# A change to a kernel

A Trainium2 kernel in raw Bass. Each change is traced through the code before it is run; then its result is given, and at the end why.

## The inputs

The reference program's inputs, by name, type and shape:

~~~text
x: float32 [3125, 256]
src: int32 [53125]
dst: int32 [53125]
L0_gnn_W1: float32 [256, 1024]
L0_gnn_b1: float32 [1024]
L0_gnn_g1: float32 [1024]
L0_gnn_beta1: float32 [1024]
L0_gnn_W2: float32 [1024, 512]
L0_gnn_b2: float32 [512]
L0_gnn_g2: float32 [512]
L0_gnn_beta2: float32 [512]
L0_gnn_W3: float32 [512, 256]
L0_gnn_b3: float32 [256]
L0_gnn_g3: float32 [256]
L0_gnn_beta3: float32 [256]
L0_mix_w_qkv: float32 [768, 256, 5]
L0_mix_bn_gamma: float32 [768]
L0_mix_bn_beta: float32 [768]
L0_mix_w_dw: float32 [768, 1, 5]
L0_mix_w_pw: float32 [768, 32, 1]
L0_mix_w_res: float32 [256, 512, 1]
L0_mix_b_res: float32 [256]
L0_ffn_attention_mask: float32 [8, 1, 1, 128]
L0_ffn_wr: float32 [256, 1]
L0_ffn_br: float32 [1]
L0_ffn_w1: float32 [256, 1024]
L0_ffn_b1: float32 [1024]
L0_ffn_w2: float32 [1024, 256]
L0_ffn_b2: float32 [256]
~~~

## The kernel

This version passes the check below. Parts that the changes do not touch are left out, as marked.

~~~python
from contextlib import ExitStack
import numpy as np
import concourse.bass as bass
from concourse import mybir
F32 = mybir.dt.float32
F16 = mybir.dt.float16
BF16 = mybir.dt.bfloat16
I32 = mybir.dt.int32
ALU = mybir.AluOpType
ACT = mybir.ActivationFunctionType
AX = mybir.AxisListType.X
N = 3125
E = 53125
P = 125
T = N // P
G = 5
D = 256
D1, D2, D3 = 1024, 512, 256
CW = G * P + 1
CH = CW // 2
NC = T // G
EC = 512
ER = -(-E // EC)
EQ = 4
HALO = 40
EW = EC + 2 * HALO
# ... lines 27 to 34 stand in the diff
PADE = NWIN * HALO + 4 * HALO
HUGE = 3e38
SHIFTS = 10
ROUNDS_EQ = HALO // SHIFTS
EQW = EC + HALO
EPS = 1e-5
F16_TOP = 32000.0
X_SCALE = 2048.0
BALL = float(np.float32(1.0 - 1e-5))
RMAX = float(np.arctanh(np.float64(np.float32(1.0 - 1e-5))))
# ... lines 45 to 50 stand in the diff
CHUNKS = (3, 4, 4, 2)
ROW = D + 3
AT_ROOT, AT_MEAN, AT_W = D, D + 1, D + 2
# ... lines 54 to 62 left out
FANNED = P // 16 * 16
PARTS_OF_ROWS = ((0, FANNED), (FANNED, P))
# ... lines 65 to 82 stand in the diff
class Steps:
    def __init__(self, eng, sem):
        self.eng, self.sem, self.base, self.k = eng, sem, 0, 0
    def did(self, ins):
        ins.then_inc(self.sem, 1)
        self.k += 1
    def settle(self):
        self.eng.wait_ge(self.sem, self.base + self.k)
# ... lines 91 to 96 left out
def free(ap, offset, dims):
    return bass.AP(ap.tensor, ap.offset + offset, [list(ap.ap[0])] + [list(d) for d in dims])
# ... lines 99 to 101 left out
def _build(ctx, nc, a, out, scratch):
    counts_dram, w_dram = scratch["counts"], scratch["w"]
    def sb(name, shape, dt):
        return ctx.enter_context(nc.sbuf_tensor(name, shape, dt))
    sems = {}
    def sem(name):
        if name not in sems:
            sems[name] = ctx.enter_context(nc.semaphore(name))
        return sems[name]
    def milestone(name):
        if name in PE_MILESTONES:
            return sem("pe_milestones")
        return sem("act_milestones" if name in ACT_MILESTONES else "dve_milestones")
# ... lines 115 to 117 left out
    big = sb("big", [128, 12800], F32)
# ... lines 119 to 121 left out
    wm = sb("wm", [128, 3328], F32)
    scr = sb("scr", [128, 15328], F32)
    ident = sb("ident", [128, 128], F32)
# ... lines 125 to 131 stand in the diff
        o = at[region]
        at[region] = o + n
        assert at[region] <= t.shape[1], (region, at[region])
        return t[:, o:o + n]
    x_rows = rows[:P, :].rearrange("p (t d) -> p t d", t=T)
    x2 = rows[:P, :].bitcast(F16).rearrange("p (t h d) -> p t h d", t=T, h=2)
# ... lines 138 to 143 stand in the diff
    h2in = big[:P, :].bitcast(F16).rearrange("p (t h d) -> p t h d", t=T, h=2)
    xn2 = big[:P, 0:T * ROW].rearrange("p (t d) -> p t d", t=T)
# ... lines 146 to 155 left out
    f2 = wb[:, 0:2048].rearrange("p (k n) -> p k n", k=8)
    f1s = wa[:, :].bitcast(F16).rearrange("p (c h n) -> p c h n", c=4, h=2)
# ... lines 158 to 163 stand in the diff
    g3r, be3r = wm[:P, 1792:2048], wm[:P, 2048:2304]
    fb2r, wrr = wm[:P, 2304:2560], wm[:P, 2560:2816]
    fb2r_slots = wm[:SL, 2304:2560]
    sT = take("scr", NT * CW).rearrange("p (m c) -> p m c", m=NT)
    veps = take("scr", CW)
    tdiv = take("scr", CW)
# ... lines 170 to 175 stand in the diff
    chosen = gram[:, 1, :].rearrange("p (h n) -> p h n", h=2)
    wdp, wdt, wds = (acc[:ER, s * EW:(s + 1) * EW] for s in range(3))
    at_edges = at["scr"]
    esrc_i = take("scr", EW)[:ER].bitcast(I32)
    edst_i = take("scr", EW)[:ER].bitcast(I32)
    esrc = take("scr", EW)[:ER]
    ekey = take("scr", EW)[:ER]
    edp = take("scr", EW)[:ER]
    edt = take("scr", EW)[:ER]
    wkey = take("scr", EW)[:ER]
    fwd = take("scr", EC)[:ER]
    bwd = take("scr", EC)[:ER]
# ... lines 188 to 190 left out
    evalue = late.bitcast(F16)
# ... lines 192 to 195 left out
    alike = [scr[:ER, s * SHIFTS * EQW // 2:(s + 1) * SHIFTS * EQW // 2].bitcast(F16).rearrange(
# ... lines 197 to 241 left out
    for _, k in SEARCH:
# ... lines 243 to 262 left out
    def c_(n):
        return take("col", n)
# ... lines 265 to 273 left out
    bng, bnb, bns, bnt, wdw, tmp6 = (c_(NT) for _ in range(6))
    zcol = c_(2)
# ... lines 276 to 280 left out
    ss1 = c_(4)
    bound = c_(8)
# ... lines 283 to 288 stand in the diff
    g_scale, g_back, hid_back, out_back = (c_(1) for _ in range(4))
    ocol, oroot = c_(G)[:P], c_(G)[:P]
    n4, f4 = (col[:P, T * n:T * n + T] for n in (1, 2))
    flagf, flagi = c_(1), c_(1).bitcast(I32)
# ... lines 293 to 316 left out
    xpoly, z_scale, z_shift = wv, y_scale, y_back
    wpieces = [(wa[:, c * 512:(c + 1) * 512], w1s[:, c]) for c in range(4)]
# ... lines 319 to 324 stand in the diff
        return psum[:, 5:7, 0:4 * P]
    def pair(i, p=128):
# ... lines 327 to 334 left out
    def turned_home(c, n, hx, j=None):
# ... lines 336 to 344 left out
    edt16 = acc[:ER, o + T:o + T + EC // 2].bitcast(BF16)
    edp16 = acc[:ER, (T - G) * D + CW + 3 * P:(T - G) * D + CW + 3 * P + EC // 2].bitcast(BF16)
    wtemp = [acc[:, o + T:o + T + 256].bitcast(F16),
             acc[:, (T - G) * D + CW + 3 * P:(T - G) * D + CW + 3 * P + 256].bitcast(F16)]
    umax_row = [acc[0:1, o:o + CW] for o in ((T - G) * D, (T - 2 * G) * D)]
    def quarter(j, width):
# ... lines 351 to 360 stand in the diff
    ROW_BUFFERS = 4 * NC
    def row_buffer(t):
        c, k, n = t % ROW_BUFFERS // 4, t % 4 // 2, t % 2
        return zT[:P, k, c * CW + n * D:c * CW + (n + 1) * D]
    def piece_buffer(c):
        if c < 2:
            return wtemp[c]
        if c < W1_PIECES:
            return spare[:, 128 + 256 * (c - 2):384 + 256 * (c - 2)].bitcast(F16)
# ... lines 370 to 377 left out
    def _(sp):
        def load(dst, src, name):
            sp.dma_start(dst, src).then_inc(sem(name), 16)
        def load_rows(dst, src, name):
            for lo, hi in PARTS_OF_ROWS:
                sp.dma_start(dst[lo:hi], src[lo:hi]).then_inc(sem(name), 16)
# ... lines 384 to 408 left out
        far = sp.value_load(flagi[0:1, 0:1], min_val=0, max_val=1)
# ... lines 410 to 490 left out
    def _(pool):
        done = Steps(pool, sem("pool_steps"))
# ... lines 493 to 498 left out
        pool.memset(wp[:, :, :], 0.0).then_inc(sem("blocks_cleared"), 1)
# ... lines 500 to 503 left out
        pool.affine_select(out=ident[:, :], in_=ident[:, :], compare_op=ALU.not_equal, fill=1.0, base=0,
                           pattern=[[-1, 128]], channel_multiplier=1).then_inc(sem("ident_ready"), 1)
        pool.wait_ge(sem("ident_ready"), 1)
# ... lines 507 to 509 left out
        pool.iota(iop_all[:P].bitcast(BF16), pattern=[[1, P], [0, 2]], base=0, channel_multiplier=0,
                  allow_small_or_imprecise_dtypes=True).then_inc(sem("ident_ready"), 1)
        pool.iota(tiles25, pattern=[[1, T]], base=0, channel_multiplier=0,
                  allow_small_or_imprecise_dtypes=True).then_inc(sem("iota_ready"), 1)
        pool.iota(group_of, pattern=[[0, 1]], base=0, channel_multiplier=1,
                  allow_small_or_imprecise_dtypes=True).then_inc(sem("iota_ready"), 1)
# ... lines 516 to 525 stand in the diff
        cells = counts_dram.rearrange("t p (n o) -> (t p n) o", o=1)
        def landing(n):
# ... lines 528 to 595 left out
        done.did(dve.scalar_tensor_tensor(out=key, in0=esrc, scalar=float(N), in1=edp,
                                          op0=ALU.mult, op1=ALU.add))
        done.settle()
        done.did(dve.scalar_tensor_tensor(out=key, in0=est, scalar=float(P * (N - 1)), in1=key,
                                          op0=ALU.mult, op1=ALU.add))
        done.did(dve.scalar_tensor_tensor(out=edp, in0=edt, scalar=-float(P), in1=edp, op0=ALU.mult, op1=ALU.add))
# ... lines 602 to 612 left out
    def _(dve):
        done = Steps(dve, sem("dve_steps"))
        def layernorm_stats(src, width, n, t):
            parts = max(1, width // 512)
# ... lines 617 to 681 left out
        def half_batch(b):
            ohp, oht = onehot[HOME[b]]
            if HOME_FREE[b]:
                dve.wait_ge(sem("degree_used"), HOME_FREE[b])
            done.did(dve.tensor_tensor(ohp, free(edp16, b * DB, [[2, DB // 2], [0, P], [1, 2]]),
                                       free(iop, 0, [[0, DB // 2], [2, P], [1, 2]]), ALU.is_equal))
            dve.tensor_tensor(oht, free(edt16, b * DB, [[2, DB // 2], [0, TW], [1, 2]]),
                              free(iop, 0, [[0, DB // 2], [2, TW], [1, 2]]), ALU.is_equal).then_inc(
                sem("onehot_done"), 1)
        dve.wait_ge(sem("edges_loaded"), 32)
        edge_keys(dve, done, ekey, esrc, edp, edt, wkey)
# ... lines 693 to 743 stand in the diff
            done.did(dve.tensor_tensor(gw[:, k, 0:512], bank(2 * k, 128, 512), wq[:, k, 0:512], ALU.mult))
# ... lines 745 to 756 stand in the diff
        done.settle()
        dve.wait_ge(milestone("bnroot_done"), AFTER["bnroot_done"])
        done.did(dve.reciprocal(tmp6, tmp6))
        done.settle()
        done.did(dve.tensor_tensor(bns, tmp6, bng, ALU.mult))
# ... lines 762 to 773 stand in the diff
        self_ = free(esrc, HALO, [[1, EC]])
# ... lines 775 to 781 stand in the diff
                    fs = sem("far_steps")
                    per = KEY_STEPS + 3 * (EC // EB)
# ... lines 784 to 787 left out
                    into = fwd if side == 0 else bwd
# ... lines 789 to 796 left out
        done.did(dve.scalar_tensor_tensor(out=bwd, in0=bwd, scalar=2.0e7, in1=free(ekey, HALO, [[1, EC]]),
                                          op0=ALU.mult, op1=ALU.add))
        done.settle()
        dve.tensor_scalar(bwd, bwd, 2.0e7, None, ALU.min).then_inc(milestone("index_ready"), 1)
# ... lines 801 to 807 stand in the diff
        dve.wait_ge(sem("iota_ready"), 2)
        dve.wait_ge(sem("ident_ready"), 2)
# ... lines 810 to 815 left out
        dve.tensor_scalar(reach, tiles25[:ER], least_tile, group_of, ALU.is_ge, ALU.mult).then_inc(
            milestone("reach_ready"), 1)
        dve.wait_ge(milestone("reach_turned"), AFTER["reach_turned"])
        dve.tensor_reduce(needed, bank(6, T, ER), AX, ALU.max).then_inc(milestone("needed_ready"), 1)
        done.did(dve.tensor_reduce(quarters, free(ident[:, :], 0, [[1, T], [TW, 4]]), AX, ALU.add))
# ... lines 821 to 826 stand in the diff
        def all_degrees():
            dve.wait_ge(sem("degree_used"), sum(DEGREE_RUNS))
# ... lines 829 to 892 left out
        def quotients(c, n):
            sides = []
            for k in (n, n + 1):
                src, half = part_of(c, k)
# ... lines 897 to 910 left out
        def key(c, n):
            src, half = part_of(c, n)
# ... lines 913 to 915 left out
        def weigh(c, n):
            src, half = part_of(c, n)
# ... lines 918 to 1032 left out
        def step1(t, b, b4, loaded, before=2):
# ... lines 1034 to 1207 left out
        done.did(dve.scalar_tensor_tensor(out=fits, in0=earlier[:, 1, :], scalar=wanted, in1=masks[:, 1, :],
                                          op0=ALU.is_lt, op1=ALU.mult))
        done.did(dve.scalar_tensor_tensor(out=slot, in0=earlier[:, 1, :], scalar=wanted, in1=earlier[:, 0, :],
                                          op0=ALU.min, op1=ALU.add))
# ... lines 1212 to 1214 left out
        done.did(dve.scalar_tensor_tensor(out=slot, in0=slot, scalar=float(SL * FAR), in1=chosen_now,
                                          op0=ALU.subtract, op1=ALU.mult))
# ... lines 1217 to 1221 left out
        done.did(dve.scalar_tensor_tensor(out=row_of, in0=tile_of, scalar=-float(SL), in1=slot, op0=ALU.mult,
                                          op1=ALU.add))
# ... lines 1224 to 1231 left out
        for lo, hi in ((0, 7), (7, PAIRS)):
# ... lines 1233 to 1282 left out
    def _(act):
        done = Steps(act, sem("act_steps"))
        act.wait_ge(sem("ident_ready"), 1)
        act.copy(ident16[:, :], ident[:, :]).then_inc(milestone("ident16_ready"), 1)
        act.preload_act_table(ACT.Sqrt)
        act.wait_ge(sem("eps_ready"), 4)
        def ground_roots(n, lo, hi):
            act.wait_ge(milestone(f"xvar_done{n}"), AFTER[f"xvar_done{n}"])
            act.activation(rstd[:, lo:hi], ca[:, lo:hi], ACT.Sqrt).then_inc(milestone(f"xroot_done{n}"), 1)
            act.wait_ge(milestone(f"ratio2_done{n}"), AFTER[f"ratio2_done{n}"])
            act.activation(cb[:, lo:hi], cb[:, lo:hi], ACT.Sqrt, scale=float(D)).then_inc(
# ... lines 1294 to 1296 left out
        def z_rows(c):
            for t in range(c * G, c * G + G):
# ... lines 1299 to 1310 stand in the diff
        z_rows(0)
        z_rows(1)
        turned_z(0)
# ... lines 1314 to 1329 stand in the diff
        squares = [(wa[:, c * 512:(c + 1) * 512], 512, None, ss1[:, c:c + 1]) for c in range(4)]
        for L, (w, nk, width, g) in enumerate(((w2, 8, D2, g1c), (w3, 4, D3, g2c))):
# ... lines 1332 to 1334 left out
        def weight_squares(lo, hi):
# ... lines 1336 to 1338 left out
            for w, width, g, into in squares[lo:hi]:
                done.settle()
                done.did(act.activation(junk[:, 0:width], w, ACT.Square, scale=1.0 if g is None else g,
                                        accum_out=into))
            if hi == len(squares):
                done.settle()
                act.activation(ssb[:, 0:8], be1c, ACT.Square).then_inc(sem("squares_done"), 1)
                act.activation(ssb[:, 8:12], be2c, ACT.Square).then_inc(sem("squares_done"), 1)
        def scale_roots():
# ... lines 1348 to 1350 left out
            act.activation(bound[:, 0:6], bank(5, 128, 6, 16), ACT.Sqrt).then_inc(milestone("bounds_read"), 1)
# ... lines 1352 to 1392 left out
        def spread(c, m):
            act.wait_ge(sem("s_done"), c * NT + (m + 1))
            act.activation(halves(sTs[c % 2][:, m, :]), pair(m % 2), ACT.Relu if m < 4 else ACT.Copy).then_inc(
                sem("s_evac"), 1)
            square(pair(m % 2), c, NT + m)
        def out_square(c, n):
            act.wait_ge(sem("o_done"), c * 4 + (n + 1))
            src, half = (hTs[c % 2], n) if n < 2 else (sTs[c % 2], n - 2)
# ... lines 1401 to 1404 left out
        def out_keep(c):
            act.wait_ge(sem("out_summed"), c + 1)
            act.copy(outs_kept, bank(4, 128, 3 * P)).then_inc(sem("out_kept"), 1)
        def out_root(c):
            act.wait_ge(sem("out_turned"), c + 1)
            act.activation(oroot, bank(4, P, G, 432), ACT.Sqrt, scale=1.0 / RMAX ** 2).then_inc(sem("out_rooted"), 1)
        def mixed_norms(c):
            for j in range(G):
# ... lines 1413 to 1415 left out
                act.activation(sqjunk, accv[:, t, :], ACT.Square, accum_out=n4[:, t:t + 1]).then_inc(
                    sem("n4_done"), 1)
        def veps_made(c):
            act.wait_ge(sem("norm_spread"), c + 1)
            act.wait_ge(sem("qk_done"), 4 * c)
            act.activation(halves(veps), pair(0), ACT.Relu, scale=1.0 / RMAX ** 2, bias=minus_one).then_inc(
                sem("u_done"), 1)
            act.wait_ge(sem("u_done"), c + 1)
            act.activation(veps, veps, ACT.Sqrt, scale=1e-30, bias=tiny).then_inc(sem("veps_done"), 1)
            act.activation(halves(umax_row[c % 2]), pair(0, 1), ACT.Relu, scale=1.0 / RMAX ** 2,
# ... lines 1426 to 1435 stand in the diff
            if (c, at) == (2, 3):
                pieces_high(0, W1_PIECES)
# ... lines 1438 to 1489 left out
        def turn_in(t, k_tiles, g, be, layer):
            act.wait_ge(sem(f"trx{layer}_done"), t + 1)
            act.wait_ge(sem(f"h{layer}_done"), t)
            for k in range(k_tiles):
                last = act.activation(xT[:, k, :], bank(5 + k // 4, 128, P, (k % 4) * P), ACT.Identity,
                                      scale=g[:, k:k + 1], bias=be[:, k:k + 1])
# ... lines 1496 to 1499 left out
        def high(t, width, tile, layer):
# ... lines 1501 to 1526 left out
        def step1(t, b, before=2):
# ... lines 1528 to 1548 left out
        def ffn_norms():
            act.wait_ge(sem("ffnw_loaded"), 32)
            for n in range(4):
                w = (wa, wb)[n // 2]
                done.did(act.activation(fjunk, w[:, n % 2 * 1024:(n % 2 + 1) * 1024], ACT.Square,
                                        accum_out=ssf[:, n:n + 1]))
# ... lines 1555 to 1576 left out
        step2(T, 1, last=True)
# ... lines 1578 to 1587 left out
        def base_row(t, upto):
# ... lines 1589 to 1595 left out
            act.activation(accv[:, t, :], pre[1][:, 0:D], ACT.Identity,
                           scale=one_more, bias=mean_part).then_inc(sem("sum_done"), 1)
        def router_sum(t):
            act.wait_ge(sem("wprod_done"), t + 1)
            act.activation(pre[1][:, D:2 * D], pre[1][:, D:2 * D], ACT.Identity,
                           accum_out=xn2[:, t, AT_W:AT_W + 1]).then_inc(sem("w_done"), 1)
# ... lines 1602 to 1624 left out
        def high_part(q):
# ... lines 1626 to 1629 left out
            act.activation(gT16[:, q % GR, 0, 0:width], gtemp[q % GR][:, 0:width], ACT.Identity,
                           scale=g_scale).then_inc(sem("ghigh_done"), 1)
        for c, tiles in enumerate(CHUNKS):
            for m in range(8):
# ... lines 1634 to 1637 left out
                act.activation(gtemp[q % GR][:, 0:tiles * SL], inner(q), ACT.Gelu_apprx_tanh,
                               scale=hid_back, bias=fb1c[:, m:m + 1]).then_inc(sem("gelu_done"), 1)
# ... lines 1640 to 1647 left out
    def _(pe):
        def mm(o, l, r, start, stop):
            return pe.matmul(o, l, r, start=start, stop=stop)
# ... lines 1651 to 1657 stand in the diff
                mm(bank(6, ER, EC), ident16[:ER, 0:ER], alike[r % 2][:, k, HALO:HALO + EC], first, final)
                last = mm(bank(7, ER, EC), ident16[:ER, 0:ER], alike[r % 2][:, k, behind:behind + EC], first, final)
            if hi == SHIFTS:
                last.then_inc(sem("alike_used"), 1)
        def turn_edges(name, b, tile):
            pe.wait_ge(milestone(f"{name}_ready"), AFTER[f"{name}_ready"])
            for g in range(EQ):
                last = pe.transpose(bank(b, 128, ER, g * ER), tile[:, g * 128:(g + 1) * 128], ident[:ER, 0:ER])
            last.then_inc(milestone(f"{name}_turned"), 1)
        def turn_reach():
            pe.wait_ge(milestone("reach_ready"), AFTER["reach_ready"])
            pe.transpose(bank(6, T, ER), reach, ident[:ER, 0:ER]).then_inc(milestone("reach_turned"), 1)
        def turn_needed():
            pe.wait_ge(milestone("needed_ready"), AFTER["needed_ready"])
            pe.transpose(bank(6, 1, T, 128), needed, ident[:T, 0:T]).then_inc(milestone("needed_turned"), 1)
        def degree(b):
            ohp, oht = onehot[HOME[b]]
            pe.wait_ge(sem("onehot_done"), b + 1)
            if b == DEGREE_RUNS[0]:
                pe.wait_ge(sem("ft_done"), G)
            for j in range(DB):
                last = mm(psum[TW * (j % 4):TW * (j % 4) + TW, 5, 0:P], oht[:, j // 2, :, j % 2],
                          ohp[:, j // 2, :, j % 2], b in (0, DEGREE_RUNS[0]) and j < 4,
# ... lines 1681 to 1697 stand in the diff
                pe.wait_ge(sem("z_done"), t + 1)
                mm(bank(0, 128, D + 1), zv[:, t, 0:128], zv[:, t, :], t == 0, False)
                last = mm(bank(0, 128, 129, LOWER), zv[:, t, 128:256], zv[:, t, 128:257], False, t == T - 1)
            return last
# ... lines 1702 to 1728 stand in the diff
                for k in range(2):
                    last = mm(bank(b, 128, n1 - n0, o), gram[:, k, m * 128:(m + 1) * 128], wq[:, k, n0:n1],
# ... lines 1731 to 1754 stand in the diff
            pe.wait_ge(sem("ft_done"), (NC - 1) * G)
# ... lines 1756 to 1758 left out
        def degrees_and_bounds():
            pe.wait_ge(sem("degree_kept"), 2)
            pe.wait_ge(milestone("squares_summed"), AFTER["squares_summed"])
            mm(bank(5, 128, 7, 16), ones[:, :], sums7, True, True).then_inc(milestone("bounds_done"), 1)
            mm(bank(5, P, T, 256), degree4, quarters, True, True).then_inc(milestone("degree_summed"), 1)
# ... lines 1764 to 1774 left out
        def norm_spread(c):
            pe.wait_ge(sem("norm_kept"), c + 1)
            pe.wait_ge(sem("s_evac"), c * NT + NT)
            pe.wait_ge(sem("sq_done"), c * 12 + 12)
            if c == 0:
                pe.wait_ge(sem("chosen_ready"), 4)
# ... lines 1781 to 1783 left out
        def hidden(c, m):
            if m >= 2:
                pe.wait_ge(sem("h_done"), c * NT + (m - 1))
            elif c >= 1:
                pe.wait_ge(sem("row_kept"), c)
                pe.wait_ge(sem("s_evac"), c * NT + (m - 1))
                pe.wait_ge(sem("sq_done"), c * 12 + (m - 1))
# ... lines 1791 to 1800 stand in the diff
        def spread(c, lo=0, hi=NT):
            hT = hTs[c % 2]
            for m in range(lo, hi):
                if m < 2:
                    pe.wait_ge(sem("h_done"), c * NT + (m + 5))
                else:
                    pe.wait_ge(sem("s_evac"), c * NT + (m - 1))
                    pe.wait_ge(sem("sq_done"), c * 12 + (NT + m - 1))
                pe.wait_ge(sem("h_done"), c * NT + (m + 1))
                for h in range(2):
                    last = mm(bank(2 * (m % 2) + h, 128, CH), wp[:, m, :], hT[:, m, h * CH:(h + 1) * CH], True, True)
                last.then_inc(sem("s_done"), 1)
                if m % 2 == 1:
                    norm_pair(c, 2 + m // 2)
        def part_of(c, n):
            return (hTs[c % 2], n) if n < 2 else (sTs[c % 2], n - 2)
        def key_sums(c, n):
            src, half = part_of(c, n)
# ... lines 1819 to 1827 left out
        def res(c, j):
            for n in range(4):
                src, half = part_of(c, n)
# ... lines 1831 to 1833 left out
        def outs(c):
# ... lines 1835 to 1837 left out
            for n in range(4):
                src, half = part_of(c, n)
# ... lines 1840 to 1850 left out
        def outs_rest(c):
            for j in range(AHEAD[c], G):
                if j == 4 and c == 0:
                    pe.wait_ge(sem("degree_kept"), 1)
                if j == 4 and c == 1:
                    pe.wait_ge(milestone("dinv_read"), AFTER["dinv_read"])
                    pe.wait_ge(milestone("bounds_read"), AFTER["bounds_read"])
# ... lines 1858 to 1868 left out
        def degrees(c, at):
            for b in range(*HALF_BATCHES[c][at]) if c < len(HALF_BATCHES) else ():
                degree(b)
# ... lines 1872 to 1891 stand in the diff
                outs(c - 1)
            if c == 2:
                degrees_and_bounds()
# ... lines 1895 to 1901 stand in the diff
            degrees(c, 0)
# ... lines 1903 to 1928 left out
        def aggregate(layer, t, k, b, parts, visit, free_sem, free_at, between=()):
# ... lines 1930 to 1984 left out
        def product2(t, lo=0, hi=8):
# ... lines 1986 to 1996 left out
        def step1(t, k, i, before=2):
# ... lines 1998 to 2142 left out
        "wdw": tiles(v["L0_mix_w_dw"][order, 0, 2]), "wpw": np.ascontiguousarray(wpw),
# ... lines 2144 to 2160 left out
~~~

## The check

Each version is built for the chip and then run in the instruction-level simulator with its race detector on. The run must end, and the outputs must be finite and agree with the reference within bounds. A version can fail by a data race, a semaphore race, a deadlock, NaN or inf, wrong values, a read of memory that it has not written, or a refusal by the build. The simulator fills memory that was never written with NaN and refuses most reads of bytes that still belong to an earlier tile.

## Change 1, to the kernel above

~~~diff
--- before.py
+++ after.py
@@ -27,8 +27,8 @@
 NWIN = -(-E // HALO)
 EB = 32
 DB = 16
-EARLY = 11
-DEGREE_RUNS = (22, 10)
+EARLY = 2
+DEGREE_RUNS = (18, 14)
 ROWS_A_GROUP = 4
 GROUPS = ER // ROWS_A_GROUP
 IN_GROUP = EQ * ROWS_A_GROUP
@@ -45,6 +45,7 @@
 ROUND = 1.5 * 2 ** 23
 NT = 6
 NORMED = 256.0
+Z_SCALE = 1024.0
 GR = 4
 KSEL = N // 2 - 1
 SL = 122
@@ -65,18 +66,18 @@
 ROWS_IN = 16 * len(PARTS_OF_ROWS)
 ACT_MILESTONES = (
     "ident16_ready", "xroot_done0", "norm_done0", "log_done0", "xroot_done1", "norm_done1", "log_done1", "zcol_done",
-    "zrow_done", "bnroot_done", "value_kept", "bounds_read",
+    "zrow_done", "wqroot_done", "bnroot_done", "value_kept", "bounds_read",
     "droot_done", "n4root_done", "tanh_done", "fnorm_done",
 )
 DVE_MILESTONES = (
     "xvar_done0", "ratio2_done0", "ratio_done0", "zscale_ready0", "xvar_done1", "ratio2_done1", "ratio_done1",
-    "zscale_ready1", "flag_part", "flag_ready", "gram_copied",
-    "wp_done", "bnvar_done", "bn_done", "index_ready", "value_ready", "edges_ready", "reach_ready", "needed_ready",
+    "zscale_ready1", "gram_copied",
+    "wqscale_done", "bnvar_done", "bn_done", "flag_part", "flag_ready", "index_ready", "value_ready", "edges_ready", "reach_ready", "needed_ready",
     "needs_ready", "squares_summed", "dinv_read", "scales_ready", "be2w_read", "n4_ready", "f4_ready", "fscale_done",
     "router_done",
 )
 PE_MILESTONES = (
-    "flag_sum", "zsum_done", "zcol_spread", "gram_turned", "gw_done", "bnsum_done", "index_turned",
+    "zsum_done", "zcol_spread", "wq_summed", "gram_turned", "gw_done", "wq_read", "bnsum_done", "flag_sum", "index_turned",
     "value_turned", "reach_turned", "needed_turned", "bounds_done", "degree_summed", "be2w_done", "fsum_done",
 )
 AFTER = {name: n + 1 for names in (ACT_MILESTONES, DVE_MILESTONES, PE_MILESTONES) for n, name in enumerate(names)}
@@ -125,7 +126,7 @@
     ones = sb("ones", [128, 128], F32)
     ident16 = sb("ident16", [128, 128], F16)
     kones = sb("kones", [128, 128], F32)
-    col = sb("col", [128, 855], F32)
+    col = sb("col", [128, 859], F32)
     at = {"scr": 0, "col": 0, "wm": 0, "big": 0}
     def take(region, n):
         t = {"scr": scr, "col": col, "wm": wm, "big": big}[region]
@@ -138,6 +139,7 @@
     accv = acc[:P, 0:T * D].rearrange("p (t d) -> p t d", t=T)
     zv = acc[:P, :].rearrange("p (t d) -> p t d", t=T)
     zT = take("big", 2 * NC * CW).rearrange("p (k c) -> p k c", k=2)
+    z16 = big[:, 0:2 * NC * CW].bitcast(F16).rearrange("p (k h c) -> p k h c", k=2, h=2)
     hT0 = take("big", NT * CW).rearrange("p (m c) -> p m c", m=NT)
     sq3 = take("big", 3 * CW).rearrange("p (m c) -> p m c", m=3)
     tdiv2 = take("big", CW)
@@ -158,6 +160,7 @@
     f2s = wb[:, 0:2048].bitcast(F16).rearrange("p (c h n) -> p c h n", c=4, h=2)
     zi = wb[:P, 0:3072].bitcast(F16)
     wq = take("wm", 2 * 768).rearrange("p (k n) -> p k n", k=2)
+    wq16 = wm[:, 0:2 * 768].bitcast(F16).rearrange("p (k h n) -> p k h n", k=2, h=2)
     wp = take("wm", NT * 128).rearrange("p (m n) -> p m n", m=NT)
     wres = take("wm", 4 * D).rearrange("p (k n) -> p k n", k=4)
     b1r, b2r, b3r = wm[:P, 0:1024], wm[:P, 1024:1536], wm[:P, 1536:1792]
@@ -170,6 +173,8 @@
     spare = take("scr", 3 * D)
     degree4, junk = spare[:, 0:P], spare[:, 128:128 + 512]
     sq = [sq3[:, m, :] for m in range(3)] + [take("scr", CW)]
+    wq_high = scr[:, at["scr"] - 882:at["scr"] - 882 + 768].bitcast(F16).rearrange("p (k n) -> p k n", k=2)
+    assert at["scr"] - 882 == SHIFTS * EQW
     gram = take("scr", 512).rearrange("p (k n) -> p k n", k=2)
     bresr = take("scr", 256)[:P]
     sqjunk = gram[:P, 0, :]
@@ -283,6 +288,7 @@
     w1_scale, w1_back, gw2_scale, gw2_back = (c_(1) for _ in range(4))
     y_scale, y_back, h2_scale = (c_(T)[:P] for _ in range(3))
     eps_x = c_(1)
+    ssq, wq_scale, wq_back = c_(2), c_(1), c_(1)
     minus_one, tiny = c_(1), c_(1)
     ssf, fnorm = c_(5), c_(3)
     f_scale, f_back = c_(2), c_(2)
@@ -319,6 +325,12 @@
     wpieces += [(wb[:, c * 512:(c + 1) * 512], w2s[:, c]) for c in range(8)]
     def bank(b, p, n, o=0):
         return psum[:p, b, o:o + n]
+    def z_parts(c, h):
+        b = 2 + c % 2 * 3
+        third = 4 if c % 2 == 0 else 1
+        parts = [(z16[:, k, h, c * CW:c * CW + 4 * P], bank(b + k, 128, 4 * P)) for k in range(2)]
+        return parts + [(z16[:, :, h, c * CW + 4 * P:c * CW + 5 * P],
+                         bank(third, 128, 2 * P).rearrange("p (k q) -> p k q", k=2))]
     def turned(b, n):
         return psum[:, b, :].bitcast(F16)[:, 0:n * (P + 1)].rearrange("p (n q) -> p n q", n=n)[:, :, 0:P]
     def turned_halves():
@@ -351,10 +363,10 @@
         return psum[32 * j:32 * j + 32, 4, 0:width]
     def res_bank(j):
         return bank(j if j < 4 else 5, P, D)
-    HOME = [b % 3 if b < 21 else (b - 21) % 2 for b in range(sum(DEGREE_RUNS))]
+    HOME = [b % 3 if b < DEGREE_RUNS[0] else (b - DEGREE_RUNS[0]) % 2 for b in range(sum(DEGREE_RUNS))]
     HOME_FREE = [max([p + 1 for p in range(b) if HOME[p] == HOME[b]], default=0) for b in range(len(HOME))]
-    HALF_BATCHES = (((11, 12), (12, 12), (12, 14), (14, 17), (17, 20), (20, 22)),
-                    ((22, 23), (23, 23), (23, 25), (25, 28), (28, 30), (30, 32)))
+    HALF_BATCHES = (((2, 3), (3, 3), (3, 6), (6, 10), (10, 14), (14, 18)),
+                    ((18, 20), (20, 20), (20, 23), (23, 27), (27, 30), (30, 32)))
     PIECES_AT = {(3, 5): (0, 4)}
     ROWS_AT = {(3, 5): (0, 12)}
     W1_PIECES = 4
@@ -516,10 +528,23 @@
         pool.wait_ge(sem("ident_ready"), 2)
         done.did(pool.memset(zv[:, :, D:D + 1], 1.0))
         done.settle()
-        pool.memset(free(zT, P * G, [[NC * CW, 2], [CW, NC], [1, 1]]), 0.0).then_inc(sem("ident_ready"), 1)
+        pool.memset(free(z16, P * G, [[NC * CW, 4], [CW, NC], [1, 1]]), 0.0).then_inc(sem("ident_ready"), 1)
         pool.wait_ge(sem("ident_ready"), 3)
         pool.wait_ge(sem("zi_ready"), 1)
         pool.tensor_copy(zi[:, (T - 1) * P:T * P], ident[:P, 0:P]).then_inc(sem("zi_ready"), 1)
+        pool.wait_ge(sem("mixw_loaded"), 16 * 10)
+        for m in range(NT):
+            pool.tensor_scalar(wp[:, m, :], wp[:, m, :], wdw[:, m:m + 1], None, ALU.mult).then_inc(sem("wp_scaled"), 1)
+        pool.wait_ge(milestone("xvar_done0"), AFTER["xvar_done0"])
+        pool.wait_ge(milestone("zsum_done"), AFTER["zsum_done"])
+        pool.tensor_copy(edp16, free(edp, HALO, [[1, EC]])).then_inc(sem("dst16_ready"), 1)
+        pool.tensor_copy(edt16, free(edt, HALO, [[1, EC]])).then_inc(sem("dst16_ready"), 1)
+        pool.wait_ge(milestone("gw_done"), AFTER["gw_done"])
+        done.did(pool.memset(chosen, 0.0))
+        done.settle()
+        for j in range(4):
+            pool.memset(chosen[32 * j:32 * j + 1, j % 2, :], 1.0).then_inc(sem("chosen_ready"), 1)
+            pool.wait_ge(sem("chosen_ready"), j + 1)
         pool.wait_ge(sem("counts_cleared"), ROWS_IN * T)
         pool.wait_ge(milestone("edges_ready"), AFTER["edges_ready"])
         pool.wait_ge(milestone("value_kept"), AFTER["value_kept"])
@@ -693,51 +718,39 @@
         for n, (lo, hi) in enumerate(GROUND):
             row_statistics(lo, hi)
             ground_scale(n, lo, hi)
-        dstf = wkey
-        done.did(dve.tensor_copy(dstf, edst_i))
-        done.settle()
-        mid, nxt, far_ = (free(dstf, HALO + s, [[1, EC]]) for s in (0, 1, HALO))
-        done.did(dve.tensor_tensor(fwd, mid, nxt, ALU.is_gt))
-        done.did(dve.tensor_tensor(bwd, mid, far_, ALU.is_equal))
-        done.settle()
-        done.did(dve.scalar_tensor_tensor(out=bwd, in0=mid, scalar=float(N), in1=bwd, op0=ALU.is_lt, op1=ALU.mult))
-        done.settle()
-        done.did(dve.tensor_tensor(fwd, fwd, bwd, ALU.max))
-        done.settle()
-        dve.tensor_reduce(flagf[:ER], fwd, AX, ALU.max).then_inc(milestone("flag_part"), 1)
-        dve.wait_ge(milestone("flag_sum"), AFTER["flag_sum"])
-        done.did(dve.tensor_scalar(flagf[0:1], bank(7, 1, 1), 1.0, None, ALU.min))
-        done.settle()
-        dve.tensor_copy(flagi[0:1, 0:1], flagf[0:1]).then_inc(milestone("flag_ready"), 1)
-        dve.wait_ge(milestone("flag_ready"), AFTER["flag_ready"])
-        far = dve.value_load(flagi[0:1, 0:1], min_val=0, max_val=1)
-        def equality(r):
+        def z_low(c):
+            for n, ((into, src), (high, _)) in enumerate(zip(z_parts(c, 1), z_parts(c, 0))):
+                dve.wait_ge(sem("zT_done"), 3 * c + n + 1)
+                dve.scalar_tensor_tensor(out=into, in0=src, scalar=Z_SCALE, in1=high, op0=ALU.mult,
+                                         op1=ALU.subtract).then_inc(sem("zlow_done"), 1)
+        def equality(r, lo=0, hi=SHIFTS):
             if r >= 2:
                 dve.wait_ge(sem("alike_used"), r - 1)
-            dve.tensor_tensor(alike[r % 2], free(ekey, 0, [[0, SHIFTS], [1, EQW]]),
-                              free(ekey, 1 + r * SHIFTS, [[1, SHIFTS], [1, EQW]]), ALU.is_equal).then_inc(
-                sem("alike_ready"), 1)
-        done.settle()
-        equality(0)
-        equality(1)
-        dve.wait_ge(milestone("zsum_done"), AFTER["zsum_done"])
-        done.did(dve.tensor_copy(edp16, free(edp, HALO, [[1, EC]])))
-        done.did(dve.tensor_copy(edt16, free(edt, HALO, [[1, EC]])))
-        done.settle()
-        half_batch(0)
+            dve.tensor_tensor(alike[r % 2][:, lo:hi, :], free(ekey, 0, [[0, hi - lo], [1, EQW]]),
+                              free(ekey, 1 + r * SHIFTS + lo, [[1, hi - lo], [1, EQW]]), ALU.is_equal).then_inc(
+                sem("alike_ready"), hi - lo)
+        done.settle()
+        z_low(0)
+        z_low(1)
+        equality(0, 0, 5)
+        z_low(2)
+        equality(0, 5, 10)
+        z_low(3)
+        equality(1, 0, 5)
+        z_low(4)
+        equality(1, 5, 10)
         dve.wait_ge(milestone("zrow_done"), AFTER["zrow_done"])
         done.did(dve.scalar_tensor_tensor(out=gram[:, 0, :], in0=zspread, scalar=nzcol[:, 0:1], in1=bank(0, 128, D),
                                           op0=ALU.mult, op1=ALU.add))
         dve.scalar_tensor_tensor(out=gram[:, 1, 128:256], in0=zspread[:, 128:256], scalar=nzcol[:, 1:2],
                                  in1=bank(0, 128, 128, LOWER), op0=ALU.mult, op1=ALU.add).then_inc(milestone("gram_copied"), 1)
+        dve.wait_ge(milestone("wqroot_done"), AFTER["wqroot_done"])
+        done.did(dve.tensor_scalar(wq_back, wq_back, 1e-20, 1.0 / F16_TOP, ALU.max, ALU.mult))
+        done.settle()
+        dve.reciprocal(wq_scale, wq_back).then_inc(milestone("wqscale_done"), 1)
         dve.wait_ge(milestone("gram_turned"), AFTER["gram_turned"])
         dve.tensor_copy(gram[:, 1, 0:128], bank(4, 128, 128)).then_inc(sem("gram_whole"), 1)
-        half_batch(1)
-        dve.wait_ge(sem("mixw_loaded"), 16 * 10)
-        for m in range(NT):
-            last = dve.tensor_scalar(wp[:, m, :], wp[:, m, :], wdw[:, m:m + 1], None, ALU.mult)
-        last.then_inc(milestone("wp_done"), 1)
-        half_batch(2)
+        equality(2)
         dve.wait_ge(milestone("gram_copied"), AFTER["gram_copied"])
         dve.wait_ge(milestone("gw_done"), AFTER["gw_done"])
         for k in range(2):
@@ -745,12 +758,12 @@
             done.did(dve.tensor_tensor(gw[:, k, 512:768], bank(1, 128, 256, 256 * k), wq[:, k, 512:768], ALU.mult))
         done.settle()
         dve.tensor_tensor(gw[:, 0, :], gw[:, 0, :], gw[:, 1, :], ALU.add).then_inc(sem("wgw_done"), 1)
-        half_batch(3)
-        done.did(dve.memset(chosen, 0.0))
-        done.settle()
-        for j in range(4):
-            dve.memset(chosen[32 * j:32 * j + 1, j % 2, :], 1.0).then_inc(sem("chosen_ready"), 1)
-        half_batch(4)
+        dve.wait_ge(sem("wgw_done"), 1)
+        dve.wait_ge(milestone("wq_read"), AFTER["wq_read"])
+        for k in range(2):
+            dve.wait_ge(sem("wq_high"), k + 1)
+            dve.scalar_tensor_tensor(out=wq16[:, k, 0, :], in0=wq[:, k, :], scalar=wq_scale, in1=wq_high[:, k, :],
+                                     op0=ALU.mult, op1=ALU.subtract).then_inc(sem("wq_low"), 1)
         dve.wait_ge(milestone("bnsum_done"), AFTER["bnsum_done"])
         dve.tensor_scalar(tmp6, bank(3, 128, NT), 1.0 / N, None, ALU.mult).then_inc(milestone("bnvar_done"), 1)
         done.did(dve.tensor_scalar(bnt, bank(3, 128, NT, 16), 1.0 / N, None, ALU.mult))
@@ -762,12 +775,28 @@
         done.settle()
         done.did(dve.tensor_tensor(bnt, bnt, bns, ALU.mult))
         done.settle()
+        done.did(dve.tensor_scalar(bns, bns, wq_back, 1.0 / Z_SCALE, ALU.mult, ALU.mult))
+        done.settle()
         dve.tensor_tensor(bnt, bnb, bnt, ALU.subtract).then_inc(milestone("bn_done"), 1)
-        equality(2)
-        half_batch(5)
         equality(3)
-        for b in range(6, EARLY - 1):
-            half_batch(b)
+        dstf = wkey
+        done.did(dve.tensor_copy(dstf, edst_i))
+        done.settle()
+        mid, nxt, far_ = (free(dstf, HALO + s, [[1, EC]]) for s in (0, 1, HALO))
+        done.did(dve.tensor_tensor(fwd, mid, nxt, ALU.is_gt))
+        done.did(dve.tensor_tensor(bwd, mid, far_, ALU.is_equal))
+        done.settle()
+        done.did(dve.scalar_tensor_tensor(out=bwd, in0=mid, scalar=float(N), in1=bwd, op0=ALU.is_lt, op1=ALU.mult))
+        done.settle()
+        done.did(dve.tensor_tensor(fwd, fwd, bwd, ALU.max))
+        done.settle()
+        dve.tensor_reduce(flagf[:ER], fwd, AX, ALU.max).then_inc(milestone("flag_part"), 1)
+        dve.wait_ge(milestone("flag_sum"), AFTER["flag_sum"])
+        done.did(dve.tensor_scalar(flagf[0:1], bank(5, 1, 1, 400), 1.0, None, ALU.min))
+        done.settle()
+        dve.tensor_copy(flagi[0:1, 0:1], flagf[0:1]).then_inc(milestone("flag_ready"), 1)
+        dve.wait_ge(milestone("flag_ready"), AFTER["flag_ready"])
+        far = dve.value_load(flagi[0:1, 0:1], min_val=0, max_val=1)
         dve.wait_ge(sem("alike_used"), ROUNDS_EQ)
         done.did(dve.tensor_copy(bwd, bank(7, ER, EC)))
         done.did(dve.tensor_copy(fwd, bank(6, ER, EC)))
@@ -775,7 +804,6 @@
         done.did(dve.tensor_tensor(self_, free(dstf, HALO, [[1, EC]]), self_, ALU.is_equal))
         done.settle()
         with dve.If(far > 0):
-            dve.wait_ge(sem("degree_used"), EARLY - 1)
             dve.memset(sqjunk[:, 0:1], 0.0).then_inc(sem("window_used"), 1)
             with dve.Fori(1, NWIN) as w:
                 for side in (0, 1):
@@ -801,7 +829,8 @@
         dve.scalar_tensor_tensor(out=fwd, in0=fwd, scalar=1.0, in1=self_, op0=ALU.add, op1=ALU.add).then_inc(
             milestone("value_ready"), 1)
         done.did(dve.tensor_reduce(least_tile, free(edt, HALO, [[1, EC]]), AX, ALU.min))
-        half_batch(EARLY - 1)
+        dve.wait_ge(sem("dst16_ready"), 2)
+        half_batch(0)
         dve.wait_ge(milestone("index_turned"), AFTER["index_turned"])
         at_r = free(bank(6, 128, EQ * ER), 0, [[1, ER], [ER, EQ]])
         dve.tensor_copy(eidx[:, :].rearrange("p (r g) -> p r g", g=EQ), at_r).then_inc(milestone("edges_ready"), 1)
@@ -821,6 +850,7 @@
         dve.wait_ge(milestone("needed_turned"), AFTER["needed_turned"])
         dve.tensor_scalar(needs[0:1, :], bank(6, 1, T, 128), 1.0, None, ALU.max).then_inc(milestone("needs_ready"), 1)
         done.settle()
+        half_batch(1)
         def first_degrees():
             dve.wait_ge(sem("degree_used"), DEGREE_RUNS[0])
             dve.tensor_copy(degree4, bank(5, 128, P)).then_inc(sem("degree_kept"), 1)
@@ -1299,12 +1329,9 @@
                 act.activation(zv[:, t, 0:D], x_rows[:, t, :], ACT.Identity, scale=z_scale[:, t:t + 1],
                                bias=z_shift[:, t:t + 1]).then_inc(sem("z_done"), 1)
         def turned_z(c):
-            for k in range(2):
-                act.wait_ge(sem("trz_done"), 3 * c + k + 1)
-                act.copy(zT[:, k, c * CW:c * CW + 4 * P], bank(2 + k, 128, 4 * P)).then_inc(sem("zT_done"), 1)
-            act.wait_ge(sem("trz_done"), 3 * c + 3)
-            act.copy(zT[:, :, c * CW + 4 * P:c * CW + 5 * P],
-                     bank(4, 128, 2 * P).rearrange("p (k q) -> p k q", k=2)).then_inc(sem("zT_done"), 1)
+            for n, (into, src) in enumerate(z_parts(c, 0)):
+                act.wait_ge(sem("trz_done"), 3 * c + n + 1)
+                act.activation(into, src, ACT.Copy, scale=Z_SCALE).then_inc(sem("zT_done"), 1)
         ground_roots(0, *GROUND[0])
         act.wait_ge(sem("ident_ready"), 3)
         act.wait_ge(milestone("zscale_ready0"), AFTER["zscale_ready0"])
@@ -1314,16 +1341,30 @@
         act.preload_act_table(ACT.Sqrt)
         ground_roots(1, *GROUND[1])
         act.wait_ge(milestone("zscale_ready1"), AFTER["zscale_ready1"])
+        z_rows(2)
+        turned_z(1)
+        z_rows(3)
+        z_rows(4)
         for c in range(2, NC):
-            z_rows(c)
-        for c in range(1, NC):
             turned_z(c)
+        act.wait_ge(sem("mixw_loaded"), 16 * 10)
+        for k in range(2):
+            act.activation(wq_high[:, k, :], wq[:, k, :], ACT.Square, accum_out=ssq[:, k:k + 1]).then_inc(
+                sem("wq_squared"), 1)
         act.wait_ge(milestone("zsum_done"), AFTER["zsum_done"])
         done.did(act.copy(zcol, free(bank(0, 128, 1, D), 0, [[LOWER + 128 - D, 2]])))
         done.settle()
         act.activation(nzcol, zcol, ACT.Copy, scale=-1.0 / N).then_inc(milestone("zcol_done"), 1)
         act.wait_ge(milestone("zcol_spread"), AFTER["zcol_spread"])
         act.copy(zspread, bank(1, 128, D)).then_inc(milestone("zrow_done"), 1)
+        act.wait_ge(milestone("wq_summed"), AFTER["wq_summed"])
+        act.activation(wq_back, bank(5, 128, 1, 410), ACT.Sqrt).then_inc(milestone("wqroot_done"), 1)
+        act.wait_ge(milestone("wqscale_done"), AFTER["wqscale_done"])
+        for k in range(2):
+            act.activation(wq_high[:, k, :], wq[:, k, :], ACT.Copy, scale=wq_scale).then_inc(sem("wq_high"), 1)
+        for k in range(2):
+            act.wait_ge(sem("wq_low"), k + 1)
+            act.copy(wq16[:, k, 1, :], wq_high[:, k, :]).then_inc(sem("wq_ready"), 1)
         act.wait_ge(milestone("bnvar_done"), AFTER["bnvar_done"])
         act.activation(tmp6, tmp6, ACT.Sqrt, bias=eps).then_inc(milestone("bnroot_done"), 1)
         act.wait_ge(milestone("bn_done"), AFTER["bn_done"])
@@ -1426,10 +1467,11 @@
                            bias=minus_one[0:1]).then_inc(sem("row_kept"), 1)
         for m in range(NT):
             spread(0, m)
+            if m == 1:
+                act.wait_ge(milestone("value_turned"), AFTER["value_turned"])
+                act.copy(evalue, bank(7, 128, EQ * ER)).then_inc(milestone("value_kept"), 1)
         norm_keep(0)
         veps_made(0)
-        act.wait_ge(milestone("value_turned"), AFTER["value_turned"])
-        act.copy(evalue, bank(7, 128, EQ * ER)).then_inc(milestone("value_kept"), 1)
         def besides(c, at):
             if c == 2 and at == 0:
                 scale_roots()
@@ -1651,7 +1693,7 @@
         pe.wait_ge(sem("ident_ready"), 3)
         pe.wait_ge(milestone("ident16_ready"), AFTER["ident16_ready"])
         def count_alike(r, lo=0, hi=SHIFTS):
-            pe.wait_ge(sem("alike_ready"), r + 1)
+            pe.wait_ge(sem("alike_ready"), r * SHIFTS + hi)
             for k in range(lo, hi):
                 first, final = r + k == 0, r * SHIFTS + k == HALO - 1
                 behind = HALO - 1 - r * SHIFTS - k
@@ -1681,17 +1723,20 @@
                           b in (DEGREE_RUNS[0] - 1, sum(DEGREE_RUNS) - 1) and j >= DB - 4)
             last.then_inc(sem("degree_used"), 1)
         def turn_z(c):
+            b = 2 + c % 2 * 3
             for k in range(2):
                 pe.wait_ge(sem("z_done"), G * c + 4)
-                pe.wait_ge(sem("zT_done"), 3 * c - 3 + k + 1 if c else 0)
+                if c >= 2:
+                    pe.wait_ge(sem("zlow_done"), 3 * c - 6 + k + 1)
                 for j in range(4):
-                    last = pe.transpose(bank(2 + k, 128, P, j * P), zv[:, G * c + j, k * 128:(k + 1) * 128],
+                    last = pe.transpose(bank(b + k, 128, P, j * P), zv[:, G * c + j, k * 128:(k + 1) * 128],
                                         ident[:P, 0:P])
                 last.then_inc(sem("trz_done"), 1)
             pe.wait_ge(sem("z_done"), G * c + 5)
-            pe.wait_ge(sem("zT_done"), 3 * c)
+            if c >= 2:
+                pe.wait_ge(sem("zlow_done"), 3 * c - 3)
             for k in range(2):
-                last = pe.transpose(bank(4, 128, P, k * P), zv[:, G * c + 4, k * 128:(k + 1) * 128], ident[:P, 0:P])
+                last = pe.transpose(bank(4 if c % 2 == 0 else 1, 128, P, k * P), zv[:, G * c + 4, k * 128:(k + 1) * 128], ident[:P, 0:P])
             last.then_inc(sem("trz_done"), 1)
         def gram_rows(lo, hi):
             for t in range(lo, hi):
@@ -1702,27 +1747,27 @@
         turn_z(0)
         gram_rows(0, 8)
         turn_z(1)
-        gram_rows(8, 12)
+        gram_rows(8, 14)
         turn_z(2)
-        gram_rows(12, 14)
-        pe.wait_ge(milestone("flag_part"), AFTER["flag_part"])
-        mm(bank(7, 1, 1), ones[:ER, 0:1], flagf[:ER], True, True).then_inc(milestone("flag_sum"), 1)
         gram_rows(14, 16)
         turn_z(3)
         gram_rows(16, 20)
         turn_z(4)
         gram_rows(20, T).then_inc(milestone("zsum_done"), 1)
-        pe.wait_ge(milestone("flag_ready"), AFTER["flag_ready"])
+        pe.wait_ge(sem("zlow_done"), 12)
         count_alike(0, 0, 3)
         pe.wait_ge(milestone("zcol_done"), AFTER["zcol_done"])
         for k in range(2):
             last = mm(bank(1, 128, 128, k * 128), free(zcol[:, k:k + 1], 0, [[0, 128]]), ident[:, :], True, True)
         last.then_inc(milestone("zcol_spread"), 1)
-        count_alike(0, 3, 6)
-        count_alike(0, 6, SHIFTS)
+        pe.wait_ge(sem("wq_squared"), 2)
+        for k in range(2):
+            last = mm(bank(5, 128, 1, 410), ones[:, :], ssq[:, k:k + 1], k == 0, k == 1)
+        last.then_inc(milestone("wq_summed"), 1)
+        count_alike(0, 3, SHIFTS)
         pe.wait_ge(milestone("gram_copied"), AFTER["gram_copied"])
         pe.wait_ge(sem("mixw_loaded"), 16 * 10)
-        pe.wait_ge(sem("zT_done"), 3 * NC)
+        pe.wait_ge(sem("zlow_done"), 3 * NC)
         pe.transpose(bank(4, 128, 128), gram[:, 0, 128:256], ident[:, :]).then_inc(milestone("gram_turned"), 1)
         def weigh_gram_halves(m):
             for n0, n1, b, o in ((0, 512, 2 * m, 0), (512, 768, 1, m * 256)):
@@ -1731,24 +1776,23 @@
                               k == 0, k == 1)
             return last
         weigh_gram_halves(1)
-        degree(0)
         pe.wait_ge(sem("gram_whole"), 1)
         weigh_gram_halves(0).then_inc(milestone("gw_done"), 1)
-        degree(1)
         for m in range(NT):
             for k in range(2):
-                mm(bank(3, 128, 1, 16 + m), wq[:, k, m * 128:(m + 1) * 128], zcol[:, k:k + 1], k == 0, k == 1)
-        degree(2)
+                last = mm(bank(3, 128, 1, 16 + m), wq[:, k, m * 128:(m + 1) * 128], zcol[:, k:k + 1], k == 0, k == 1)
+        last.then_inc(milestone("wq_read"), 1)
+        count_alike(1, 0, 5)
         pe.wait_ge(sem("wgw_done"), 1)
         for m in range(NT):
             last = mm(bank(3, 128, 1, m), gw[:, 0, m * 128:(m + 1) * 128], ones[:, 0:1], True, True)
         last.then_inc(milestone("bnsum_done"), 1)
-        count_alike(1)
-        degree(3)
-        degree(4)
+        count_alike(1, 5, SHIFTS)
+        count_alike(2)
         pe.wait_ge(milestone("bn_done"), AFTER["bn_done"])
-        pe.wait_ge(milestone("wp_done"), AFTER["wp_done"])
-        pe.wait_ge(sem("zT_done"), 3 * NC)
+        pe.wait_ge(sem("wq_ready"), 2)
+        pe.wait_ge(sem("wp_scaled"), NT)
+        pe.wait_ge(sem("zlow_done"), 3 * NC)
         def bias_product():
             pe.wait_ge(sem("layerw_loaded"), 48)
             pe.wait_ge(sem("cols_loaded"), 80)
@@ -1791,10 +1835,11 @@
                 if c >= 2:
                     pe.wait_ge(sem("ft_done"), (c - 2) * G + 2 * m + 2)
             for k in range(2):
-                for h in range(2):
-                    o = c * CW + h * CH
-                    last = mm(bank(2 * (m % 2) + h, 128, CH), wq[:, k, m * 128:(m + 1) * 128],
-                              zT[:, k, o:o + CH], k == 0, k == 1)
+                for hx, hw in ((0, 0), (1, 0), (0, 1)):
+                    for h in range(2):
+                        o = c * CW + h * CH
+                        last = mm(bank(2 * (m % 2) + h, 128, CH), wq16[:, k, 1 - hw, m * 128:(m + 1) * 128],
+                                  z16[:, k, hx, o:o + CH], k == 0 and (hx, hw) == (0, 0), k == 1 and (hx, hw) == (0, 1))
             last.then_inc(sem("qkv_done"), 1)
             if m in (3, 5):
                 norm_pair(c, m // 2 - 1)
@@ -1872,20 +1917,19 @@
         for m in range(NT):
             hidden(0, m)
             if m == 2:
-                count_alike(2)
-            if m == 4:
-                degree(5)
-        count_alike(3)
-        for b in range(6, EARLY - 1):
-            degree(b)
-        spread(0)
+                count_alike(3)
+                pe.wait_ge(milestone("flag_part"), AFTER["flag_part"])
+                mm(bank(5, 1, 1, 400), ones[:ER, 0:1], flagf[:ER], True, True).then_inc(milestone("flag_sum"), 1)
+        spread(0, 0, 2)
+        turn_edges("index", 6, bwd)
+        turn_edges("value", 7, fwd)
+        spread(0, 2, 4)
+        turn_reach()
+        spread(0, 4, NT)
         norm_pair(0, 5)
         norm_spread(0)
-        turn_edges("index", 6, bwd)
-        turn_edges("value", 7, fwd)
-        turn_reach()
         turn_needed()
-        BETWEEN = {(0, 5): HALF_BATCHES[0][2], (1, 1): (23, 25), (1, 2): (25, 26), (1, 3): (26, 27), (1, 4): (27, 28)}
+        BETWEEN = {(0, 5): HALF_BATCHES[0][2], (1, 1): (20, 22), (1, 2): (22, 23), (1, 3): (23, 25), (1, 4): (25, 27)}
         for c in range(NC):
             key_sums(c, 0)
             if c >= 1:
@@ -1895,7 +1939,8 @@
             if c >= 1:
                 outs_turned(c - 1)
             if c == 0:
-                degree(EARLY - 1)
+                for b in range(EARLY):
+                    degree(b)
             key_sums(c, 1)
             if c >= 1:
                 outs_rest(c - 1)
~~~

### Trace

1. Hunks in order.
 - EARLY 2, DEGREE_RUNS (18, 14), new HOME, HALF_BATCHES and BETWEEN.
 - Milestone lists gain wqroot, wqscale, wq_summed and wq_read. The flag milestones move later, and wp_done goes.
 - `col` grows by 4. New views are z16 (over zT), wq16 (over wq) and wq_high (in scr).
 - z_parts uses banks 2, 3, 4 or 5, 6, 1.
 - Pool takes over wp scaling, edp16/edt16 and chosen.
 - DVE gains z_low, split equality and wq low halves. Its flag work moves after bn_done.
 - ACT writes z and wq high halves and copies evalue earlier.
 - PE gets three fp16 products per k in hidden, a flag sum in bank 5, and moved edge turns.

2. Space. The new columns are ssq 2, wq_scale 1 and wq_back 1, together 4, and 855 becomes 859. For wq_high, scr holds sT 6*626=3756, veps to 4382, tdiv to 5008, spare to 5776 and sq[3] to 6402. 6402-882=5520=10*552, so the assert holds. wq_high covers 5520..6288. alike ends at 5520. It overlaps spare's tail and sq[3], whose printed uses come after qkv. PE waits `wq_ready` 2 before those products. Closed.

3. z banks. Can PE overwrite a bank that is still being read? turn_z(2), k=0 waits `zlow_done` 1, and its third part waits 3. turn_z(3) waits 4, 5, 6. turn_z(4) waits 7, 8, 9. DVE's zlow read follows `zT_done` 3c+n+1, so ACT has finished with that bank too. count_alike(0,0,3) writes banks 6 and 7 after `zlow_done` 12, which covers chunk 3 in banks 5, 6, 1. Chunk 4 sits in 2, 3, 4, and PE waits 15 before gram_turned writes bank 4. ACT and DVE never read a bank at the same time here. Bank collisions close.

4. z progress. ACT does rows 0, rows 1, turned 0, rows 2, turned 1, rows 3, rows 4, then turned 2 to 4. PE's gram_rows(8,14) needs z_done 14, and rows 2 gives 15. turn_z(2) needs z_low(0), which needs only turned 0. turn_z(3) needs z_low(1). DVE's equality(0) and (1) wait for nothing between these. No cycle.

5. alike counts. equality adds 5, 5, 5, 5, 10, 10. count_alike waits for 3, 10, 15, 20, 30, 40. equality(2) waits `alike_used` 1, given before gram_copied is needed. equality(3) waits 2, given by count_alike(1,5,10), which follows bnsum_done. PE asks for 40 only in hidden m=2. Closed.

6. wq split. ACT squares into wq_high and signals `wq_squared`. PE sums into bank 5 column 410 after zlow 12, and ACT roots it. DVE clamps, settles and takes the reciprocal, then ACT scales. Can DVE read wq_scale unordered? `wq_high` comes from ACT after wqscale_done, so the order is transitive. Writing wq16[:,k,0] overlays wq[:,k,0:384]. PE's last wq read is `wq_read`, and DVE's gw products are covered by `wgw_done`. The fp16 write at byte 2n trails the fp32 read at 4n. ACT writes half 1 after `wq_low` k+1. hidden reads index 1-hw, so hw=0 is the high half, as written.

7. Scale. z is times 1024 and wq times 32000/norm. bnt uses unscaled bns and settles before bns is multiplied by wq_back/1024. bank(3,..,16+m) reads unsplit wq. The low-by-low product is the only term dropped. Values hold on the printed lines.

8. z pads. The memset steps 3130 over 4 rows and 626 over 5 in fp16, which is both k and both h, column 625. PE waits `ident_ready` 3. All operands are written.

9. Flag. Bank 5 column 400 is written at hidden m=2, after ACT has read column 410: wqroot_done leads to wqscale_done, wq_high, wq_low and wq_ready, which PE waited for. The first degree batch needs `onehot_done` 1, which DVE gives after reading the flag. dstf overwrites wkey after its last printed use. The milestone order matches issue order on each engine. SP's `value_load` now depends on the mix weights. If SP issued those after it, the start would hang, but lines 384 to 408 are left out.

10. Pool. edp16/edt16 wait for zsum_done, after all PE reads of zv. chosen waits for gw_done, the last PE gram read, and PE waits `chosen_ready` 4. wp is scaled after mixw_loaded 160, and PE waits `wp_scaled` 6. DVE's half_batch(0) waits `dst16_ready` 2. The Trainium skill's GPSIMD page bars Pool from PSUM, and all these operands are in SBUF.

11. Moved turns. PE spread 0 and 1, then index, which needs DVE past `alike_used` 4 and the flag sum, both issued earlier. ACT waits value_turned after its spread 1, which PE reaches without ACT's later work. PE's spread 2 waits `s_evac` 1, already given. reach uses bank 6 after DVE copied eidx out. needed_turned follows norm_spread, whose printed waits are met by ACT and Pool. No cycle.

12. Degree runs. Batches 0,1 then 2..18 and 18..32 cover all 32 once. BETWEEN gives 20..27, equal to stages 2 and 3 of run two. Batch 18 starts the second run and still sits at (1,0), where 22 sat. HOME restarts at 18 with homes 0 and 1, and HOME_FREE[18] is 16. The third home is last used at 17, earlier than 20 before. Closed.

13. Layout against row_buffer. Old chunk c lived in fp32 columns c*626. Now chunk c of a half lives in h*1565+c*313. Rows 8..11 use columns 1252..1764, which now hold chunk 4's high half. Is a write there ordered after hidden(4,·)? ROWS_AT places rows 0 to 12 at (3,5), late in chunk 3. The write and any wait before it are in lines left out. If it waited only on chunk 2's products, this would be a data race. If it waited on all of them, it is safe. It stays open and is not proved either way.

14. Forecast. No printed line yields a certain fault. The riskiest new access is the in-place wq16 write, closed by `wait_ge(milestone("wq_read"))`. The residual doubts are row_buffer over the new z16 layout, where a data race would appear, and SP's load order. A pass is more likely.

Verdict before the run: it passes the check (chance of passing: 64 in 100).

### Result

The version produced NaN or inf.

~~~text
NonfiniteError: big has 614 nan elements, 1.5325479233226837%
~~~

## Trying a fix

Step 13 left this fault open. 614 NaN at 1.5325% means 40064 elements, or 128 by 313: one `z16[:, k, hx, o:o + CH]` operand of `hidden`. `row_buffer(8)` starts at fp32 column 1252, fp16 2504, where chunk 4's high half begins. Fp32 bits read as fp16 fit a scattered 614; the early load is likely ROWS_AT's.

~~~diff
--- before.py
+++ after.py
@@ -374,5 +374,5 @@
     def row_buffer(t):
         c, k, n = t % ROW_BUFFERS // 4, t % 4 // 2, t % 2
-        return zT[:P, k, c * CW + n * D:c * CW + (n + 1) * D]
+        return zT[:P, k, n * NC * CH + c * D:n * NC * CH + (c + 1) * D]
     def piece_buffer(c):
         if c < 2:
~~~

Each quarter of `z16` is 1565 fp32 columns, 313 per chunk. Five buffers take 1280, so the 20 stay disjoint. Rows 0 to 11 end at 768, below chunk 3 at 939; rows 12 to 15 end at 1024, below chunk 4 at 1252. Every row now touches no chunk later than its old one, so waits that served before still suffice. The risk is a left-out user of columns between the old buffers, or a hidden second fault; a pass is more likely. Chance of passing: 74 in 100.

The patched version passed the check.

The pass confirms that the old `row_buffer` slices were the fault and that the new ones cure it in the simulator; the patched version was not run on a chip. No wait is added and no part of the change is given up. Which chunk's operand held the NaN is not shown: row 8 over chunk 4, and `ROWS_AT` as the load's time, were guesses at left-out lines. No other printed place needs the same mend.

## Why change 1 failed

The deciding rule is containment, and it comes from the code's layout arithmetic: a buffer freed by the end of one chunk must reach no later chunk that its load does not wait for. Before the change, `zT[:P, k, c * CW + n * D:...]` kept both buffers of index c, 512 columns, inside chunk c's 626. That protected a load that waits for chunk c's products. Afterwards the buffers of c = 0 cover columns 0..512, while chunk 0's high half ends at 313, so chunk 1's first `CH` operand, fp16 626..939, is also fully covered. If loads follow chunk by chunk (the gate is left out), `hidden(1, m)` would be hit first. The runs do not separate that order from the one in the try.

A chip would be harmed too: the product's operand really would be overwritten (not run).

The trace in hindsight. Step 13 reached the right place, with correct column numbers, though of 1252..1764 only 1252..1565 is chunk 4's high half and the rest is chunk 0's low half. It left the question open: "It stays open and is not proved either way." It tried only rows 8..11 against chunk 4, and took `ROWS_AT = {(3, 5): (0, 12)}` for the load time, though no printed line says that it gates the loads.

The same sum for c = 0 gives an overrun too. The change leaves `row_buffer` untouched while the chunk it was carved from moves. That broken containment was visible before the run and outweighed an assumed late load.

Step 13 also named only a data race. The report was of NaN, which fp32 bits read as fp16 can give. Step 14 called the in-place `wq16` write the riskiest access, yet the wait on `wq_read` does protect it. Step 9's doubt about SP's load order has no fault behind it in the simulator: the patched version keeps that order and passes.

To carry over. When a buffer is split into half-width planes under the same storage, recompute every older alias of it for each chunk index. Check that each alias still reaches no chunk later than the one whose completion frees it, or that the write into it also waits for that later chunk.
